# A change to a kernel

A Trainium2 kernel in Tile for eight cores. Each change is traced through the code before it is run; then its result is given, and at the end why.

## The inputs

From the reference program:

~~~python
kernel_name = 'mk_macaron_d1_jaxref_r4_64ac9c'
~~~

The reference program's inputs, by name, type and shape, before any split over the cores:

~~~text
L0_attn_x: bfloat16 [8, 512, 512]
L0_attn_Wq: bfloat16 [512, 512]
L0_attn_Wk: bfloat16 [512, 512]
L0_attn_Wv: bfloat16 [512, 512]
L0_attn_Wo: bfloat16 [512, 512]
L0_ffn_w_gate_up: bfloat16 [4096, 512]
L0_ffn_w_proj: bfloat16 [512, 2048]
~~~

## The kernel

This version passes the check below.

~~~python
from concourse import mybir
import concourse.bass as bass
AX = ("core_a", "core_b", "hbm")
GROUPS = [list(range(8))]
def input_shard_spec():
    return {
        "L0_attn_x": (AX, None, None),
        "L0_ffn_w_gate_up": (AX, None),
        "L0_ffn_w_proj": (None, AX),
    }
def kernel(tc, ins, outs):
    nc = tc.nc
    bf, f32, u16 = mybir.dt.bfloat16, mybir.dt.float32, mybir.dt.uint16
    A, AF, X = mybir.AluOpType, mybir.ActivationFunctionType, mybir.AxisListType.X
    out = outs[0]
    from contextlib import ExitStack
    with ExitStack() as st:
        cp = st.enter_context(tc.sbuf_pool(name="cp", bufs=1))
        wk = st.enter_context(tc.sbuf_pool(name="wk", bufs=2))
        wnp = st.enter_context(tc.sbuf_pool(name="wnp", bufs=2))
        zp = st.enter_context(tc.sbuf_pool(name="zp", bufs=4))
        pp_ = st.enter_context(tc.sbuf_pool(name="pp", bufs=2))
        mm = st.enter_context(tc.psum_pool(name="mm", bufs=2))
        at = st.enter_context(tc.psum_pool(name="at", bufs=1))
        tpp = st.enter_context(tc.psum_pool(name="tpp", bufs=1))
        mi = st.enter_context(tc.psum_pool(name="mi", bufs=1))
        wgu = cp.tile([128, 4, 512], bf, name="wgu")
        gsrc = ins["L0_ffn_w_gate_up"].rearrange("(a p) d -> p a d", p=128)
        xt = cp.tile([128, 4, 512], bf, name="xt")
        xsrc = ins["L0_attn_x"][0].rearrange("(a p) d -> p a d", p=128)
        wpj = cp.tile([128, 4, 256], bf, name="wpj")
        nc.sync.dma_start(out=wgu[:, 0, :], in_=gsrc[:, 0, :])
        nc.scalar.dma_start(out=xt[:, 0:2, :], in_=xsrc[:, 0:2, :])
        nc.sync.dma_start(out=wgu[:, 1:4, :], in_=gsrc[:, 1:4, :])
        nc.scalar.dma_start(out=wpj[:], in_=ins["L0_ffn_w_proj"].rearrange("(a p) h -> p a h", p=128))
        nc.sync.dma_start(out=xt[:, 2:4, :], in_=xsrc[:, 2:4, :])
        ident = cp.tile([128, 128], bf, name="ident")
        nc.gpsimd.memset(ident[:], 1.0)
        nc.gpsimd.affine_select(out=ident[:], in_=ident[:], pattern=[[1, 128]], compare_op=A.is_equal, fill=0.0, base=0, channel_multiplier=-1)
        mhalf = cp.tile([128, 1], f32, name="mhalf")
        nc.gpsimd.memset(mhalf[:], -0.5)
        ones = cp.tile([128, 1], bf, name="ones")
        nc.gpsimd.memset(ones[:], 1.0)
        smask = cp.tile([128, 256], f32, name="smask")
        nc.gpsimd.memset(smask[:], 0.0)
        nc.gpsimd.affine_select(out=smask[:], in_=smask[:], pattern=[[1, 256]], compare_op=A.is_ge, fill=1e30, base=0, channel_multiplier=-1)
        nc.gpsimd.affine_select(out=smask[:], in_=smask[:], pattern=[[-1, 256]], compare_op=A.is_ge, fill=1e30, base=128, channel_multiplier=1)
        col = cp.tile([128, 2], f32, name="col")
        nc.gpsimd.memset(col[:], -0.25)
        for r in range(4):
            nc.gpsimd.memset(col[32 * r : 32 * r + 16, 1:2], 0.0)
        nc.gpsimd.tensor_scalar(col[:, 0:1], col[:, 1:2], -1.0, -0.25, A.mult, A.add)
        qsel = (col[:, 0:1], col[:, 1:2])
        guw = [cp.tile([128, 8, 4, 128], bf, name=f"guw{p}") for p in range(4)]
        wpw = [cp.tile([128, 8, 512], bf, name=f"wpw{p}") for p in range(2)]
        mine = [cp.tile([128, 512], bf, name=f"mine{p}") for p in range(6)]
        def quant(w3, ng):
            s = wk.tile([128, ng], f32, name="q_s")
            nc.vector.tensor_reduce(s[:], w3, X, A.add, apply_absolute_value=True)
            sc = wk.tile([128, ng], bf, name="q_sc")
            nc.vector.tensor_scalar(sc[:], s[:], 1.0 / 64, 1e-8, A.mult, A.max)
            th = wk.tile([128, ng], bf, name="q_th")
            nc.vector.tensor_scalar(th[:], sc[:], 0.5, None, A.mult)
            ab = wk.tile([128, ng, 64], bf, name="q_ab")
            nc.vector.tensor_scalar(ab[:].bitcast(u16), w3.bitcast(u16), 0x7FFF, None, A.bitwise_and)
            on = wk.tile([128, ng, 64], bf, name="q_on")
            nc.vector.tensor_tensor(on[:], ab[:], th[:].unsqueeze(2).to_broadcast([128, ng, 64]), A.is_gt)
            sg = wk.tile([128, ng, 64], bf, name="q_sg")
            nc.vector.scalar_tensor_tensor(
                sg[:].bitcast(u16), w3.bitcast(u16), 0x8000, sc[:].bitcast(u16).unsqueeze(2).to_broadcast([128, ng, 64]), A.bitwise_and, A.bitwise_or
            )
            wq = wk.tile([128, ng, 64], bf, name="q_w")
            nc.vector.tensor_tensor(wq[:], on[:], sg[:], A.mult)
            return wq
        cst = ExitStack()
        cc = cst.enter_context(tc.collective(replica_groups=GROUPS, shared_outs=[g[:] for g in guw] + [w[:] for w in wpw], sems=6))
        xnT = {}
        def layernorm_T(src, dst, blk, eng):
            stt = wk.tile([128, nc.vector.BN_STATS_DIM], f32, name="ln_s")
            nc.vector.bn_stats(stt[:], src)
            mv = wk.tile([128, 2], f32, name="ln_mv")
            nc.vector.bn_aggr(mv[:], stt[:])
            rs = wk.tile([128, 1], f32, name="ln_r")
            nc.gpsimd.tensor_scalar(rs[:], mv[:, 1:2], 1e-5, None, A.add)
            nc.gpsimd.tensor_tensor(rs[:], rs[:], mhalf[:], A.pow)
            xn = wk.tile([128, 512], bf, name="ln_x")
            nc.vector.tensor_scalar(xn[:], src, mv[:, 0:1], rs[:], A.subtract, A.mult)
            tp = tpp.tile([128, 4, 128], bf, name="tp", tag="tp")
            for k in range(4):
                nc.tensor.transpose(tp[:, k, :], xn[:, k * 128 : k * 128 + 128], ident[:])
            d = dst[:, :, blk * 128 : blk * 128 + 128]
            if eng == "act":
                nc.scalar.copy(d, tp[:])
            else:
                nc.vector.tensor_copy(d, tp[:])
        for p in range(4):
            wq = quant(wgu[:, p, :].rearrange("p (g e) -> p g e", e=64), 8)
            tp = tpp.tile([128, 4, 128], bf, name="tp", tag="tp")
            wqf = wq[:].rearrange("p g e -> p (g e)")
            for k in range(4):
                nc.tensor.transpose(tp[:, k, :], wqf[:, k * 128 : k * 128 + 128], ident[:])
            nc.scalar.copy(mine[p][:].rearrange("p (k h) -> p k h", k=4), tp[:])
            cc.remote_dma_broadcast_einops(guw[p][:].rearrange("p r k h -> p r (k h)"), mine[p][:], remote_sem=cc.sems[p], repeat="R p f -> S p R f")
            if p == 0:
                xnT[0] = cp.tile([128, 4, 256], bf, name="xnT0", tag="xT0")
                for b in range(2):
                    layernorm_T(xt[:, b, :], xnT[0], b, "act")
        for a in range(1):
            wq = quant(wpj[:].rearrange("p a (g e) -> p (a g) e", e=64), 16)
            wqf = wq[:].rearrange("p (a g) e -> p a (g e)", a=4)
            for pp in range(2):
                tp = tpp.tile([128, 4, 128], bf, name="tp", tag="tp")
                for k in range(4):
                    nc.tensor.transpose(tp[:, k, :], wqf[:, k, pp * 128 : pp * 128 + 128], ident[:])
                nc.scalar.copy(mine[4 + pp][:].rearrange("p (k h) -> p k h", k=4), tp[:])
                cc.remote_dma_broadcast_einops(wpw[pp][:], mine[4 + pp][:], remote_sem=cc.sems[4 + pp], repeat="R p f -> S p R f")
        xnT[1] = cp.tile([128, 4, 256], bf, name="xnT1", tag="xT1")
        for b in range(2):
            layernorm_T(xt[:, 2 + b, :], xnT[1], b, "act")
        for i in range(4):
            cc.wait_inc(cc.sems[i], 16, acquire=[guw[i][:]])
        for i in range(2):
            cc.wait_inc(cc.sems[4 + i], 16, acquire=[wpw[i][:]])
        cst.close()
        wT = {}
        for n in ("Wq", "Wk", "Wv", "Wo"):
            wT[n] = cp.tile([128, 4, 512], bf, name="t" + n)
            wn = wnp.tile([128, 4, 512], bf, name="n" + n, tag="wn")
            nc.scalar.dma_start(out=wn[:], in_=ins["L0_attn_" + n].rearrange("(a p) d -> p a d", p=128))
            for a in range(4):
                tp = tpp.tile([128, 4, 128], bf, name="tpw", tag="tp")
                for k in range(4):
                    nc.tensor.transpose(tp[:, k, :], wn[:, a, k * 128 : k * 128 + 128], ident[:])
                nc.scalar.copy(wT[n][:, :, a * 128 : a * 128 + 128], tp[:])
        def ffn_up(xT, tag):
            h = cp.tile([128, 16, 256], bf, name="h" + tag, tag="h")
            sq = cp.tile([128, 16, 256], bf, name="sq" + tag, tag="sq")
            for p in range(4):
                for c in range(4):
                    j = 4 * c + p
                    ps = mm.tile([128, 512], f32, name="ps_gu", tag="mm")
                    for k in range(4):
                        nc.tensor.matmul(ps[:, 0:256], guw[p][:, c, k, :], xT[:, k, :], start=k == 0, stop=k == 3)
                    for k in range(4):
                        nc.tensor.matmul(ps[:, 256:512], guw[p][:, c + 4, k, :], xT[:, k, :], start=k == 0, stop=k == 3)
                    g = wk.tile([128, 256], bf, name="g")
                    nc.scalar.activation(g[:], ps[:, 0:256], AF.Silu)
                    nc.vector.tensor_tensor(h[:, j, :], ps[:, 256:512], g[:], A.mult)
                    nc.gpsimd.tensor_tensor(sq[:, j, :], h[:, j, :], h[:, j, :], A.mult)
            return h, sq
        def ffn_down(h, sq, b, res, dst):
            ss = mi.tile([128, 1], f32, name="ss", tag="mi")
            ps = mm.tile([128, 512], f32, name="ps_dn", tag="mm")
            t = slice(b * 128, b * 128 + 128)
            for i in range(16):
                pp, c = i // 8, i % 8
                j = 2 * c + pp
                nc.tensor.matmul(ps[:], h[:, j, t], wpw[pp][:, c, :], start=i == 0, stop=i == 15)
            for j in range(16):
                nc.tensor.matmul(ss[:], sq[:, j, t], ones[:], start=j == 0, stop=j == 15)
            iv = wk.tile([128, 1], f32, name="iv")
            nc.vector.tensor_scalar(iv[:], ss[:], 1.0 / 2048, 1.1920929e-07, A.mult, A.add)
            nc.gpsimd.tensor_tensor(iv[:], iv[:], mhalf[:], A.pow)
            nc.gpsimd.tensor_scalar(iv[:], iv[:], 0.5, None, A.mult)
            nc.vector.scalar_tensor_tensor(dst, ps[:], iv[:], res, A.mult, A.add)
        x1 = cp.tile([128, 4, 512], f32, name="x1")
        x2 = cp.tile([128, 4, 512], f32, name="x2")
        Q = [[cp.tile([128, 4, 128], bf, name=f"Q{v}{q}") for q in range(4)] for v in range(2)]
        K = [cp.tile([128, 4, 128], bf, name=f"K{q}") for q in range(4)]
        V = [cp.tile([128, 32, 17], bf, name=f"V{q}") for q in range(4)]
        for q in range(4):
            nc.gpsimd.memset(V[q][:, :, 16:17], 1.0)
        def qkv(xT, half):
            for n in ("Wk", "Wq"):
                for tp in range(2):
                    ps = mm.tile([128, 2, 256], f32, name="ps_qk", tag="mm")
                    for i in range(2):
                        t = 2 * tp + i
                        for k in range(4):
                            nc.tensor.matmul(ps[:, i, :], wT[n][:, k, t * 128 : t * 128 + 128], xT[:, k, :], start=k == 0, stop=k == 3)
                    for b in range(2):
                        s = ps[:, :, b * 128 : b * 128 + 128]
                        if n == "Wk":
                            nc.scalar.copy(K[2 * half + b][:, 2 * tp : 2 * tp + 2, :], s)
                        else:
                            nc.vector.tensor_scalar(Q[0][2 * half + b][:, 2 * tp : 2 * tp + 2, :], s, qsel[0], None, A.mult)
                            nc.scalar.activation(Q[1][2 * half + b][:, 2 * tp : 2 * tp + 2, :], s, AF.Copy, scale=qsel[1])
            for b in range(2):
                ps = mm.tile([128, 512], f32, name="ps_v", tag="mm")
                for k in range(4):
                    nc.tensor.matmul(ps[:], xT[:, k, b * 128 : b * 128 + 128], wT["Wv"][:, k, :], start=k == 0, stop=k == 3)
                nc.scalar.copy(V[2 * half + b][:, :, 0:16], ps[:].rearrange("p (h d) -> p h d", d=16))
        def attn(q):
            kbs = [q - 1, q] if q else [0]
            nk = len(kbs)
            W = 128 * nk
            nm = wk.tile([128, 32], f32, name="nm")
            ao = wk.tile([128, 512], bf, name="ao")
            pv = None
            for t in range(4):
                S = at.tile([128, 8, 256], f32, name="S", tag="S")
                for i, kb in enumerate(kbs):
                    for v in range(2):
                        for r in range(4):
                            rs = slice(32 * r, 32 * r + 32)
                            nc.tensor.matmul(S[:, 2 * r + v, i * 128 : i * 128 + 128], Q[v][q][rs, t, :], K[kb][rs, t, :], start=True, stop=True, tile_position=(32 * r, 0))
                if t % 2 == 0:
                    pv = mi.tile([128, 16, 17], f32, name="pv", tag="mi")
                for hp in range(2):
                    P = pp_.tile([128, 4, 256], bf, name="P")
                    for hh in range(4):
                        h8 = 4 * hp + hh
                        h = 8 * t + h8
                        Z = zp.tile([128, 256], f32, name="Z")
                        nc.vector.tensor_tensor_reduce(
                            out=Z[:, 0:W], in0=S[:, h8, 0:W], in1=smask[:, 256 - W : 256],
                            scale=1.0, scalar=3e38, op0=A.add, op1=A.min, accum_out=nm[:, h : h + 1],
                        )
                        nc.scalar.activation(P[:, hh, 0:W], Z[:, 0:W], AF.Exp, bias=nm[:, h : h + 1], scale=-1.0)
                    pt = tpp.tile([128, 8, 128], bf, name="pt", tag="tp")
                    for hh in range(4):
                        for i in range(nk):
                            nc.tensor.transpose(pt[:, hh * nk + i, :], P[:, hh, i * 128 : i * 128 + 128], ident[:])
                    PT = pp_.tile([128, 8, 128], bf, name="PT")
                    nc.vector.tensor_copy(PT[:, 0 : 4 * nk, :], pt[:, 0 : 4 * nk, :])
                    for hh in range(4):
                        h = 8 * t + 4 * hp + hh
                        for i, kb in enumerate(kbs):
                            nc.tensor.matmul(pv[:, h % 16, :], PT[:, hh * nk + i, :], V[kb][:, h, :], start=i == 0, stop=i == nk - 1)
                if t % 2:
                    rc = wk.tile([128, 16], f32, name="rc")
                    nc.vector.reciprocal(rc[:], pv[:, :, 16])
                    th = t // 2
                    nc.vector.tensor_tensor(
                        ao[:, th * 256 : th * 256 + 256].rearrange("p (h d) -> p h d", d=16), pv[:, :, 0:16], rc[:].unsqueeze(2).to_broadcast([128, 16, 16]), A.mult
                    )
            tp = tpp.tile([128, 4, 128], bf, name="tp", tag="tp")
            for k in range(4):
                nc.tensor.transpose(tp[:, k, :], ao[:, k * 128 : k * 128 + 128], ident[:])
            aT = wk.tile([128, 4, 128], bf, name="aT")
            nc.scalar.copy(aT[:], tp[:])
            ps = mm.tile([128, 512], f32, name="ps_o", tag="mm")
            for k in range(4):
                nc.tensor.matmul(ps[:], aT[:, k, :], wT["Wo"][:, k, :], start=k == 0, stop=k == 3)
            nc.vector.tensor_tensor(x2[:, q, :], ps[:], x1[:, q, :], A.add)
        h, sq = {}, {}
        y = cp.tile([128, 4, 512], bf, name="y")
        xaT, xbT = {}, {}
        def first(half):
            h, sq = ffn_up(xnT[half], f"a{half}")
            xaT[half] = cp.tile([128, 4, 256], bf, name=f"xaT{half}", tag=f"xT{half}")
            for b in range(2):
                q = 2 * half + b
                ffn_down(h, sq, b, xt[:, q, :], x1[:, q, :])
                layernorm_T(x1[:, q, :], xaT[half], b, "act")
        def mid(half):
            qkv(xaT[half], half)
            xbT[half] = cp.tile([128, 4, 256], bf, name=f"xbT{half}", tag=f"xT{half}")
            for b in range(2):
                q = 2 * half + b
                attn(q)
                layernorm_T(x2[:, q, :], xbT[half], b, "act")
        def last(half):
            h, sq = ffn_up(xbT[half], f"b{half}")
            for b in range(2):
                q = 2 * half + b
                ffn_down(h, sq, b, x2[:, q, :], y[:, q, :])
        first(0)
        mid(0)
        first(1)
        mid(1)
        last(0)
        last(1)
        ev = [cp.tile([128, 8, 2, 512], bf, name=f"every{half}") for half in range(1)]
        for half in range(2):
            with tc.collective(replica_groups=GROUPS, shared_outs=[ev[0][:]], sems=1) as c2:
                c2.remote_dma_broadcast_einops(ev[0][:].rearrange("p r a d -> p r (a d)"), y[:, 2 * half : 2 * half + 2, :].rearrange("p a d -> p (a d)"), remote_sem=c2.sems[0], repeat="R p f -> S p R f")
                c2.wait_inc(c2.sems[0], 16, acquire=[ev[0][:]])
            for a in range(2):
                nc.sync.dma_start(out=out.rearrange("b (a p) d -> p b a d", p=128)[:, :, 2 * half + a, :], in_=ev[0][:, :, a, :])
~~~

## The check

Each version is built for the chip and then run in the instruction-level simulator with its race detector on. The run must end, and the outputs must be finite and agree with the reference within bounds. A version can fail by a data race, a semaphore race, a deadlock, NaN or inf, wrong values, a read of memory that it has not written, or a refusal by the build. The simulator fills memory that was never written with NaN and refuses most reads of bytes that still belong to an earlier tile. Tile gives a tile its slot at its first write; tiles of one tag take their slots in the order in which the code first writes them, while other ready work may be reordered; a deadlock over slots is found when the kernel is built.

## Change 1, to the kernel above

~~~diff
--- before.py
+++ after.py
@@ -75,7 +75,7 @@
         cst = ExitStack()
         cc = cst.enter_context(tc.collective(replica_groups=GROUPS, shared_outs=[g[:] for g in guw] + [w[:] for w in wpw], sems=6))
         xnT = {}
-        def layernorm_T(src, dst, blk, eng):
+        def ln_norm(src):
             stt = wk.tile([128, nc.vector.BN_STATS_DIM], f32, name="ln_s")
             nc.vector.bn_stats(stt[:], src)
             mv = wk.tile([128, 2], f32, name="ln_mv")
@@ -85,14 +85,14 @@
             nc.gpsimd.tensor_tensor(rs[:], rs[:], mhalf[:], A.pow)
             xn = wk.tile([128, 512], bf, name="ln_x")
             nc.vector.tensor_scalar(xn[:], src, mv[:, 0:1], rs[:], A.subtract, A.mult)
+            return xn
+        def ln_T(xn, dst, blk):
             tp = tpp.tile([128, 4, 128], bf, name="tp", tag="tp")
             for k in range(4):
                 nc.tensor.transpose(tp[:, k, :], xn[:, k * 128 : k * 128 + 128], ident[:])
-            d = dst[:, :, blk * 128 : blk * 128 + 128]
-            if eng == "act":
-                nc.scalar.copy(d, tp[:])
-            else:
-                nc.vector.tensor_copy(d, tp[:])
+            nc.scalar.copy(dst[:, :, blk * 128 : blk * 128 + 128], tp[:])
+        def layernorm_T(src, dst, blk, eng):
+            ln_T(ln_norm(src), dst, blk)
         for p in range(4):
             wq = quant(wgu[:, p, :].rearrange("p (g e) -> p g e", e=64), 8)
             tp = tpp.tile([128, 4, 128], bf, name="tp", tag="tp")
@@ -132,8 +132,18 @@
                 for k in range(4):
                     nc.tensor.transpose(tp[:, k, :], wn[:, a, k * 128 : k * 128 + 128], ident[:])
                 nc.scalar.copy(wT[n][:, :, a * 128 : a * 128 + 128], tp[:])
-        def ffn_up(xT, tag):
-            h = cp.tile([128, 16, 256], bf, name="h" + tag, tag="h")
+        x1 = cp.tile([128, 4, 512], f32, name="x1")
+        x2 = x1
+        y = cp.tile([128, 4, 512], bf, name="y")
+        Q = [[cp.tile([128, 4, 128], bf, name=f"Q{v}{q}") for q in range(4)] for v in range(2)]
+        K = [cp.tile([128, 4, 128], bf, name=f"K{q}") for q in range(4)]
+        V = [cp.tile([128, 32, 17], bf, name=f"V{q}") for q in range(4)]
+        for q in range(4):
+            nc.gpsimd.memset(V[q][:, :, 16:17], 1.0)
+        xaT = [cp.tile([128, 4, 256], bf, name=f"xaT{i}") for i in range(2)]
+        xbT = [cp.tile([128, 4, 256], bf, name=f"xbT{i}") for i in range(2)]
+        def ffn(xT, tag, half, res, dst, ln):
+            h = cp.tile([128, 16, 256], bf, name="h" + tag, tag=f"h{half}")
             sq = cp.tile([128, 16, 256], bf, name="sq" + tag, tag="sq")
             for p in range(4):
                 for c in range(4):
@@ -143,34 +153,43 @@
                         nc.tensor.matmul(ps[:, 0:256], guw[p][:, c, k, :], xT[:, k, :], start=k == 0, stop=k == 3)
                     for k in range(4):
                         nc.tensor.matmul(ps[:, 256:512], guw[p][:, c + 4, k, :], xT[:, k, :], start=k == 0, stop=k == 3)
-                    g = wk.tile([128, 256], bf, name="g")
-                    nc.scalar.activation(g[:], ps[:, 0:256], AF.Silu)
+                    th = wk.tile([128, 256], f32, name="th")
+                    nc.scalar.activation(th[:], ps[:, 0:256], AF.Tanh, scale=0.5)
+                    g = wk.tile([128, 256], f32, name="g")
+                    nc.vector.scalar_tensor_tensor(g[:], th[:], 1.0, ps[:, 0:256], A.add, A.mult)
                     nc.vector.tensor_tensor(h[:, j, :], ps[:, 256:512], g[:], A.mult)
                     nc.gpsimd.tensor_tensor(sq[:, j, :], h[:, j, :], h[:, j, :], A.mult)
-            return h, sq
-        def ffn_down(h, sq, b, res, dst):
-            ss = mi.tile([128, 1], f32, name="ss", tag="mi")
-            ps = mm.tile([128, 512], f32, name="ps_dn", tag="mm")
-            t = slice(b * 128, b * 128 + 128)
-            for i in range(16):
-                pp, c = i // 8, i % 8
-                j = 2 * c + pp
-                nc.tensor.matmul(ps[:], h[:, j, t], wpw[pp][:, c, :], start=i == 0, stop=i == 15)
-            for j in range(16):
-                nc.tensor.matmul(ss[:], sq[:, j, t], ones[:], start=j == 0, stop=j == 15)
-            iv = wk.tile([128, 1], f32, name="iv")
-            nc.vector.tensor_scalar(iv[:], ss[:], 1.0 / 2048, 1.1920929e-07, A.mult, A.add)
-            nc.gpsimd.tensor_tensor(iv[:], iv[:], mhalf[:], A.pow)
-            nc.gpsimd.tensor_scalar(iv[:], iv[:], 0.5, None, A.mult)
-            nc.vector.scalar_tensor_tensor(dst, ps[:], iv[:], res, A.mult, A.add)
-        x1 = cp.tile([128, 4, 512], f32, name="x1")
-        x2 = cp.tile([128, 4, 512], f32, name="x2")
-        Q = [[cp.tile([128, 4, 128], bf, name=f"Q{v}{q}") for q in range(4)] for v in range(2)]
-        K = [cp.tile([128, 4, 128], bf, name=f"K{q}") for q in range(4)]
-        V = [cp.tile([128, 32, 17], bf, name=f"V{q}") for q in range(4)]
-        for q in range(4):
-            nc.gpsimd.memset(V[q][:, :, 16:17], 1.0)
-        def qkv(xT, half):
+                    yield "up"
+            for b in range(2):
+                q = 2 * half + b
+                t = slice(b * 128, b * 128 + 128)
+                ps = mm.tile([128, 512], f32, name="ps_dn", tag="mm")
+                for i in range(16):
+                    pp, c = i // 8, i % 8
+                    j = 2 * c + pp
+                    nc.tensor.matmul(ps[:], h[:, j, t], wpw[pp][:, c, :], start=i == 0, stop=i == 15)
+                    if i % 4 == 3 and i < 15:
+                        yield "dn"
+                ss = mi.tile([128, 1], f32, name="ss", tag="mi")
+                for j in range(16):
+                    nc.tensor.matmul(ss[:], sq[:, j, t], ones[:], start=j == 0, stop=j == 15)
+                iv = wk.tile([128, 1], f32, name="iv")
+                nc.vector.tensor_scalar(iv[:], ss[:], 1.0 / 2048, 4 * 1.1920929e-07, A.mult, A.add)
+                nc.gpsimd.tensor_tensor(iv[:], iv[:], mhalf[:], A.pow)
+                nc.gpsimd.tensor_scalar(iv[:], iv[:], 0.5, None, A.mult)
+                nc.vector.scalar_tensor_tensor(dst[:, q, :], ps[:], iv[:], res[:, q, :], A.mult, A.add)
+                yield "dn"
+                if ln is not None:
+                    xn = ln_norm(dst[:, q, :])
+                    if b == 0:
+                        late = xn
+                    else:
+                        ln_T(late, ln, 0)
+                        yield "ln"
+                        ln_T(xn, ln, 1)
+                        yield "ln"
+        def qkv(half):
+            xT = xaT[half]
             for n in ("Wk", "Wq"):
                 for tp in range(2):
                     ps = mm.tile([128, 2, 256], f32, name="ps_qk", tag="mm")
@@ -185,92 +204,131 @@
                         else:
                             nc.vector.tensor_scalar(Q[0][2 * half + b][:, 2 * tp : 2 * tp + 2, :], s, qsel[0], None, A.mult)
                             nc.scalar.activation(Q[1][2 * half + b][:, 2 * tp : 2 * tp + 2, :], s, AF.Copy, scale=qsel[1])
+                    yield "qk"
             for b in range(2):
                 ps = mm.tile([128, 512], f32, name="ps_v", tag="mm")
                 for k in range(4):
                     nc.tensor.matmul(ps[:], xT[:, k, b * 128 : b * 128 + 128], wT["Wv"][:, k, :], start=k == 0, stop=k == 3)
                 nc.scalar.copy(V[2 * half + b][:, :, 0:16], ps[:].rearrange("p (h d) -> p h d", d=16))
-        def attn(q):
-            kbs = [q - 1, q] if q else [0]
-            nk = len(kbs)
-            W = 128 * nk
-            nm = wk.tile([128, 32], f32, name="nm")
-            ao = wk.tile([128, 512], bf, name="ao")
-            pv = None
-            for t in range(4):
+                yield "v"
+        def attn(half):
+            P, PT, pv, ao, nm = {}, {}, {}, {}, {}
+            qt = [(q, t) for q in (2 * half, 2 * half + 1) for t in range(4)]
+            def kbs(q):
+                return [q - 1, q] if q else [0]
+            def scores(q, t):
+                W = 128 * len(kbs(q))
+                if t == 0:
+                    nm[q] = wk.tile([128, 32], f32, name="nm")
+                    ao[q] = wk.tile([128, 512], bf, name="ao")
                 S = at.tile([128, 8, 256], f32, name="S", tag="S")
-                for i, kb in enumerate(kbs):
-                    for v in range(2):
+                for v in range(2):
+                    for i, kb in enumerate(kbs(q)):
                         for r in range(4):
                             rs = slice(32 * r, 32 * r + 32)
                             nc.tensor.matmul(S[:, 2 * r + v, i * 128 : i * 128 + 128], Q[v][q][rs, t, :], K[kb][rs, t, :], start=True, stop=True, tile_position=(32 * r, 0))
-                if t % 2 == 0:
-                    pv = mi.tile([128, 16, 17], f32, name="pv", tag="mi")
                 for hp in range(2):
-                    P = pp_.tile([128, 4, 256], bf, name="P")
+                    P[q, t, hp] = pp_.tile([128, 4, 256], bf, name="P")
                     for hh in range(4):
                         h8 = 4 * hp + hh
-                        h = 8 * t + h8
+                        m = nm[q][:, 8 * t + h8 : 8 * t + h8 + 1]
                         Z = zp.tile([128, 256], f32, name="Z")
                         nc.vector.tensor_tensor_reduce(
                             out=Z[:, 0:W], in0=S[:, h8, 0:W], in1=smask[:, 256 - W : 256],
-                            scale=1.0, scalar=3e38, op0=A.add, op1=A.min, accum_out=nm[:, h : h + 1],
+                            scale=1.0, scalar=3e38, op0=A.add, op1=A.min, accum_out=m,
                         )
-                        nc.scalar.activation(P[:, hh, 0:W], Z[:, 0:W], AF.Exp, bias=nm[:, h : h + 1], scale=-1.0)
-                    pt = tpp.tile([128, 8, 128], bf, name="pt", tag="tp")
-                    for hh in range(4):
-                        for i in range(nk):
-                            nc.tensor.transpose(pt[:, hh * nk + i, :], P[:, hh, i * 128 : i * 128 + 128], ident[:])
-                    PT = pp_.tile([128, 8, 128], bf, name="PT")
-                    nc.vector.tensor_copy(PT[:, 0 : 4 * nk, :], pt[:, 0 : 4 * nk, :])
-                    for hh in range(4):
-                        h = 8 * t + 4 * hp + hh
-                        for i, kb in enumerate(kbs):
-                            nc.tensor.matmul(pv[:, h % 16, :], PT[:, hh * nk + i, :], V[kb][:, h, :], start=i == 0, stop=i == nk - 1)
-                if t % 2:
+                        nc.scalar.activation(P[q, t, hp][:, hh, 0:W], Z[:, 0:W], AF.Exp, bias=m, scale=-1.0)
+            def trans(q, t, hp):
+                nk = len(kbs(q))
+                pt = tpp.tile([128, 8, 128], bf, name="pt", tag="tp")
+                for hh in range(4):
+                    for i in range(nk):
+                        nc.tensor.transpose(pt[:, hh * nk + i, :], P[q, t, hp][:, hh, i * 128 : i * 128 + 128], ident[:])
+                PT[q, t, hp] = pp_.tile([128, 8, 128], bf, name="PT")
+                eng = nc.vector.tensor_copy if hp == 0 or nk == 1 else nc.scalar.copy
+                eng(PT[q, t, hp][:, 0 : 4 * nk, :], pt[:, 0 : 4 * nk, :])
+            def values(q, t, hp):
+                nk = len(kbs(q))
+                if t % 2 == 0 and hp == 0:
+                    pv[q] = mi.tile([128, 16, 17], f32, name="pv", tag="mi")
+                for hh in range(4):
+                    h = 8 * t + 4 * hp + hh
+                    for i, kb in enumerate(kbs(q)):
+                        nc.tensor.matmul(pv[q][:, h % 16, :], PT[q, t, hp][:, hh * nk + i, :], V[kb][:, h, :], start=i == 0, stop=i == nk - 1)
+                if t % 2 and hp:
                     rc = wk.tile([128, 16], f32, name="rc")
-                    nc.vector.reciprocal(rc[:], pv[:, :, 16])
-                    th = t // 2
+                    nc.vector.reciprocal(rc[:], pv[q][:, :, 16])
+                    o = t // 2 * 256
                     nc.vector.tensor_tensor(
-                        ao[:, th * 256 : th * 256 + 256].rearrange("p (h d) -> p h d", d=16), pv[:, :, 0:16], rc[:].unsqueeze(2).to_broadcast([128, 16, 16]), A.mult
+                        ao[q][:, o : o + 256].rearrange("p (h d) -> p h d", d=16), pv[q][:, :, 0:16], rc[:].unsqueeze(2).to_broadcast([128, 16, 16]), A.mult
                     )
-            tp = tpp.tile([128, 4, 128], bf, name="tp", tag="tp")
-            for k in range(4):
-                nc.tensor.transpose(tp[:, k, :], ao[:, k * 128 : k * 128 + 128], ident[:])
-            aT = wk.tile([128, 4, 128], bf, name="aT")
-            nc.scalar.copy(aT[:], tp[:])
-            ps = mm.tile([128, 512], f32, name="ps_o", tag="mm")
-            for k in range(4):
-                nc.tensor.matmul(ps[:], aT[:, k, :], wT["Wo"][:, k, :], start=k == 0, stop=k == 3)
-            nc.vector.tensor_tensor(x2[:, q, :], ps[:], x1[:, q, :], A.add)
-        h, sq = {}, {}
-        y = cp.tile([128, 4, 512], bf, name="y")
-        xaT, xbT = {}, {}
-        def first(half):
-            h, sq = ffn_up(xnT[half], f"a{half}")
-            xaT[half] = cp.tile([128, 4, 256], bf, name=f"xaT{half}", tag=f"xT{half}")
-            for b in range(2):
-                q = 2 * half + b
-                ffn_down(h, sq, b, xt[:, q, :], x1[:, q, :])
-                layernorm_T(x1[:, q, :], xaT[half], b, "act")
-        def mid(half):
-            qkv(xaT[half], half)
-            xbT[half] = cp.tile([128, 4, 256], bf, name=f"xbT{half}", tag=f"xT{half}")
-            for b in range(2):
-                q = 2 * half + b
-                attn(q)
-                layernorm_T(x2[:, q, :], xbT[half], b, "act")
-        def last(half):
-            h, sq = ffn_up(xbT[half], f"b{half}")
-            for b in range(2):
-                q = 2 * half + b
-                ffn_down(h, sq, b, x2[:, q, :], y[:, q, :])
-        first(0)
-        mid(0)
-        first(1)
-        mid(1)
-        last(0)
-        last(1)
+            def outp(q):
+                tp = tpp.tile([128, 4, 128], bf, name="tp", tag="tp")
+                for k in range(4):
+                    nc.tensor.transpose(tp[:, k, :], ao[q][:, k * 128 : k * 128 + 128], ident[:])
+                aT = wk.tile([128, 4, 128], bf, name="aT")
+                nc.scalar.copy(aT[:], tp[:])
+                yield "o"
+                ps = mm.tile([128, 512], f32, name="ps_o", tag="mm")
+                for k in range(4):
+                    nc.tensor.matmul(ps[:], aT[:, k, :], wT["Wo"][:, k, :], start=k == 0, stop=k == 3)
+                nc.vector.tensor_tensor(x2[:, q, :], ps[:], x1[:, q, :], A.add)
+                xn = ln_norm(x2[:, q, :])
+                yield "o"
+                ln_T(xn, xbT[half], q % 2)
+                yield "o"
+            prev = None
+            pend = None
+            for q, t in qt:
+                scores(q, t)
+                yield "S"
+                if prev:
+                    trans(*prev, 1)
+                    yield "T"
+                    values(*prev, 0)
+                    values(*prev, 1)
+                    yield "V"
+                    if prev[1] == 3:
+                        pend = outp(prev[0])
+                if pend is not None:
+                    for z in pend:
+                        yield z
+                    pend = None
+                trans(q, t, 0)
+                yield "T"
+                prev = (q, t)
+            trans(*prev, 1)
+            yield "T"
+            values(*prev, 0)
+            values(*prev, 1)
+            yield "V"
+            yield from outp(prev[0])
+        def run(g, n=10**9):
+            for _ in range(n):
+                if next(g, None) is None:
+                    return False
+            return True
+        def weave(main, fill, ratio, keep=0):
+            acc = 0.0
+            while next(main, None) is not None:
+                acc += ratio
+                while acc >= 1:
+                    acc -= 1
+                    next(fill, None)
+        with tc.manual_schedule(engines={mybir.EngineType.PE}):
+            run(ffn(xnT[0], "a0", 0, xt, x1, xaT[0]))
+            f = ffn(xnT[1], "a1", 1, xt, x1, xaT[1])
+            run(f, 3)
+            weave(qkv(0), f, 0.34)
+            a = attn(0)
+            weave(a, f, 0.65)
+            run(f)
+            run(qkv(1))
+            f = ffn(xbT[0], "b0", 0, x2, y, None)
+            run(f, 1)
+            weave(attn(1), f, 0.6)
+            run(f)
+            run(ffn(xbT[1], "b1", 1, x2, y, None))
         ev = [cp.tile([128, 8, 2, 512], bf, name=f"every{half}") for half in range(1)]
         for half in range(2):
             with tc.collective(replica_groups=GROUPS, shared_outs=[ev[0][:]], sems=1) as c2:
~~~

### Trace

1. Hunks in order.
 - `layernorm_T` is split into `ln_norm` (tags ln_s, ln_mv, ln_r, ln_x in `wk`, 2 slots each) and `ln_T` (tag tp).
 - x1, y, Q, K, V move up; `x2 = x1`; xaT and xbT become four separate `cp` tiles.
 - `ffn_up` and `ffn_down` merge into the generator `ffn`, with tags h0/h1 and sq; Silu becomes Tanh; the epsilon becomes 4 times as large; `ss` still has tag mi.
 - `qkv` becomes a generator.
 - `attn` becomes a generator over (q, t) with skewed stages; `pv` has tag mi, `pt` has tag tp, S has tag S.
 - The driver: `run`, `weave`, and `tc.manual_schedule(engines={mybir.EngineType.PE})` around their calls.

2. Arithmetic of the new gate. `th` = tanh(gate/2), and `scalar_tensor_tensor(g[:], th[:], 1.0, ps[:, 0:256], A.add, A.mult)` gives (th+1)*gate = 2*silu(gate). So h is doubled and its mean square is 4 times as large. The epsilon `4 * 1.1920929e-07` scales with it, so h times iv equals the old product. One input is in SBUF and one in PSUM, which respects the rule in the Trainium skill's PSUM page of at most one PSUM tensor input for VectorE. The values hold.

3. `x2 = x1`: is anything overwritten too early? `nc.vector.tensor_tensor(x2[:, q, :], ps[:], x1[:, q, :], A.add)` is elementwise in place at the same offsets. The old x1 block q has no later reader: `ln_norm(dst)` of the first ffn is written earlier. The last ffn reads x2 as `res`, which is the intended value. No loss.

4. PSUM space: mm 2 slots of 2 KiB = 2 banks. S is 8*256*4 = 8 KiB = 4 banks, one slot. tp is at most 8*128*2 = 2 KiB, one bank. mi holds pv at 16*17*4 = 1088 B or ss, one bank and one slot. The sum is 8 banks, all of PSUM, and mi has exactly one slot.

5. Question: with PE order fixed as written, can `ss` and `pv` want the single mi slot in a crossed order? `pv[q]` is created at `if t % 2 == 0 and hp == 0`. Its last PE writes and its reads (`reciprocal`, the multiply) come with `if t % 2 and hp`, so it lives from values(q, even t) to values(q, odd t). Several yields lie between. The filler's `ss = mi.tile(...)` must not fall there, so the yields are counted.

6. Yields of `ffn`. The `up` loops give 1..16. For b=0, i=3, 7, 11 give 17, 18, 19; resume 20 runs i=12..15, then all `ss` matmuls and iv, then yields 20. Resume 21 does `ln_norm` and the first quarter of b=1; 22 and 23 follow; resume 24 holds the second `ss`; 25 and 26 are ln_T. So `ss` is written on resumes 20 and 24.

7. Fills before attention. `run(f, 3)` uses 3. `weave(qkv(0), f, 0.34)`: qkv yields 4 "qk" and 2 "v", six in all. acc reaches 1.02 at yield 3 and 1.04 at yield 6, so two fills. Five resumes are used, and `ss` for b=0 is the 15th fill within `weave(a, f, 0.65)`, while the second is the 19th.

8. Yields of `attn(0)`:
 - (0,0): S1, T2.
 - (0,1): S3, T4, V5, T6. V5 runs values(0,0): pv[0] opens.
 - (0,2): S7, T8, V9, T10. V9 runs values(0,1): it closes.
 - (0,3): S11, T12, V13, T14. V13 opens the second pv.
 - (1,0): S15, T16, V17 closes, then outp's o18, o19, o20, then T21.
 - (1,1): S22, T23, V24, T25. V24 runs values(1,0): pv[1] opens.
 - (1,2): S26, T27, V28, T29. V28 runs values(1,1): it closes.
 - (1,3): S30, T31, V32 opens, T33.
 - Tail: T34, V35 closes, o36, o37, o38.

9. Placing fill 15. After main yield 23 the accumulated total is 0.65*23 = 14.95, so 14 fills are done. After yield 24 it is 15.6, so the 15th fill runs right after V24. That fill is resume 20 of f, the one with `nc.tensor.matmul(ss[:], sq[:, j, t], ones[:], ...)`. At that point pv[1] has been written by values(1,0), and values(1,1) is four yields ahead. The rounding margins, 0.05 and 0.6, are far beyond float error.

10. Consequence. `ss` takes its slot at its first write, which needs the release of pv[1]. That release needs the matmuls of values(1,1) and the `reciprocal` and multiply after them. Under `manual_schedule` for PE the values(1,1) matmuls stand behind the `ss` matmuls in the PE queue, and the Trainium skill's TensorE page says matmuls start and complete in program order. `ss` waits for pv[1], and pv[1] waits behind `ss`: a cycle. Nothing can reorder it on PE.

11. A second placement. `f = ffn(xbT[0], "b0", ...)` with `run(f, 1)` leaves `ss` of b=0 as the 19th fill at 0.6. 0.6*31 = 18.6 and 0.6*32 = 19.2, so it follows yield 32, which in `attn(1)` opens the second pv of q=3; it closes only at 35. The same cycle exists there, independently of the first.

12. Other tags, briefly. mm: one ps_dn may be held across yields, but the other users of mm finish theirs inside one main step, and two slots serve that. S has one slot, and its readers are VectorE only, all after their matmuls, before the next S. tp tiles are each filled and evacuated inside one step, so none stays open over a yield. The P tag has 2 slots: P(q,t,0) of the next t waits for P(prev,0), whose transposes already ran; P(q,t,1) waits for P(prev,1), whose `trans(*prev, 1)` follows the S matmuls, which need no P. No cycle there. sq has one slot, but a1's writes wait only for a0's `ss`, which is earlier in PE order.

13. Weighing. The arithmetic, the in-place residual and the bank total stand. The mi slot is crossed between `pv` and `ss` at two fixed points, on every schedule, since PE order is pinned and the counts are static. That would be met when the kernel is built, before any value is computed. Forecast: a deadlock over the single mi slot, first at the `ss` of ffn a1, b=0, between values(1,0) and values(1,1).

Verdict before the run: it deadlocks (chance of passing: 4 in 100).

### Result

The version was refused by the build.

~~~text
ValueError: Not enough space for pool "pp" with 8 kb per partition, max_allocated=0 in MemoryType.SB. There was 7.375 kb per partition left
Pool allocated at kernel.py:29
~~~

## Trying a fix

The message says that pool "pp" needs 8 kb: P and PT, 2048 bytes each, two slots each. Only 7.375 kb was left, so 0.625 kb is missing. The change took `x2` away from `cp` (8 kb less) but gave `h` a second tag (8 kb more) and gave `xaT` and `xbT` four tiles of 2 kb with tags of their own, where they had shared xT0 and xT1 with `xnT`. In `wk`, `th` and the wider `g` add 3 kb. The net growth is 11 kb. The four separate tiles do not serve the interleaving. `xnT[i]`, `xaT[i]` and `xbT[i]` are live one after another, so the old tags give back 8 kb. Steps 9 to 11 also find `ss` and `pv` crossed in mi; `ss` moves to tp.

~~~diff
--- before.py
+++ after.py
@@ -141,6 +141,6 @@
         for q in range(4):
             nc.gpsimd.memset(V[q][:, :, 16:17], 1.0)
-        xaT = [cp.tile([128, 4, 256], bf, name=f"xaT{i}") for i in range(2)]
-        xbT = [cp.tile([128, 4, 256], bf, name=f"xbT{i}") for i in range(2)]
+        xaT = [cp.tile([128, 4, 256], bf, name=f"xaT{i}", tag=f"xT{i}") for i in range(2)]
+        xbT = [cp.tile([128, 4, 256], bf, name=f"xbT{i}", tag=f"xT{i}") for i in range(2)]
         def ffn(xT, tag, half, res, dst, ln):
             h = cp.tile([128, 16, 256], bf, name="h" + tag, tag=f"h{half}")
@@ -171,5 +171,5 @@
                     if i % 4 == 3 and i < 15:
                         yield "dn"
-                ss = mi.tile([128, 1], f32, name="ss", tag="mi")
+                ss = tpp.tile([128, 1], f32, name="ss", tag="tp")
                 for j in range(16):
                     nc.tensor.matmul(ss[:], sq[:, j, t], ones[:], start=j == 0, stop=j == 15)
~~~

The shared tags free 8 kb against 0.625 kb missing. Each `xaT[i]` is first written after the last matmul on `xnT[i]`, and each `xbT[i]` after qkv(i), so the pinned PE order stays feasible. `ss` is filled and read within one resume, as every tp tile is, so no slot stays open over a yield; PSUM stays at 8 banks and mi serves `pv` alone. The remaining risk is a slot cycle or value fault that the space error hid. Chance of passing: 86 in 100.

The patched version passed the check.

The pass confirms that the pools now fit and that the reused tags and the moved `ss` bring no fault the check finds; the patched version was not run on a chip. The patch cures the refusal and keeps the interleaving. It gives up the separate tiles: writes to `xaT` and `xbT` now wait for the earlier tile's readers, and `ss` waits its turn in tp. The `ss` hunk was not tested alone, so the mi cycle is not proven.

## Why change 1 failed

The rule that decides is the message's own: a pool must fit in the SBUF that the pools before it leave, slots included. Before the change about 11 KiB more was free, and tiles whose lives follow one another shared xT0 and xT1. Counted against the 208 KiB of the Trainium skill's SBUF page, the first four pools take about 205,280 B, with `BN_STATS_DIM` taken as 6 and each tile rounded up to 32 B per partition; that agrees with the build to within 160 B.

On a chip. The build refuses this version, so no program exists and nothing reaches a chip.

The trace in hindsight. No step added up SBUF bytes. Step 1 listed "xaT and xbT become four separate `cp` tiles" and the h0/h1 tags, and step 4 added up PSUM alone, so it was assumed that SBUF had room. All shapes but the width of `ln_s` were printed; with `pp` the pools overshoot by 480 B by the sum above and by 640 B by the message, so bytes had to be counted.

Step 13 therefore ranked wrongly: a refusal over space was met first.

The crossed mi slot of steps 5 to 11 was not run. Its counts recheck: the first `ss` is the 15th fill, after yield 24, with `pv[1]` open; in `attn(1)` it is the 19th fill, after yield 32. The message neither confirms nor refutes that cycle, and neither does the pass, since the patched version leaves mi to `pv` alone.

To carry over. When a change gives tiles their own tags, widens dtypes or adds work tiles in an SBUF-heavy kernel, add up every pool in bytes, slots included, before tracing schedules. A tile freed elsewhere, as by `x2 = x1`, may already be spent on another new tag.
